# A change to a kernel

A Trainium2 kernel in raw Bass. Each change is traced through the code before it is run; then its result is given, and at the end why.

## The inputs

From the reference program:

~~~python
kernel_name = 'mk_conv_preact_d2_conv_nchw256_r2_e0f8a0'
~~~

The reference program's inputs, by name, type and shape:

~~~text
x: float32 [4, 128, 32, 32]
L0_conv_w_off: float32 [27, 128, 3, 3]
L0_conv_b_off: float32 [27]
L0_conv_weight: float32 [128, 128, 3, 3]
L0_conv_bias: float32 [128]
L0_conv_gamma: float32 [128]
L0_conv_beta: float32 [128]
L1_conv_w1: float32 [128, 128, 3, 3]
L1_conv_gamma1: float32 [128]
L1_conv_beta1: float32 [128]
L1_conv_w2: float32 [128, 128, 3, 3]
L1_conv_gamma2: float32 [128]
L1_conv_beta2: float32 [128]
~~~

## The kernel

This version passes the check below. Parts that the changes do not touch are left out, as marked.

~~~python
from contextlib import ExitStack
import concourse.bass as bass
from concourse import mybir
F32 = mybir.dt.float32
F32R = mybir.dt.float32r
I32 = mybir.dt.int32
ALU = mybir.AluOpType
ACT = mybir.ActivationFunctionType
AX = mybir.AxisListType
B, C, H, W = 4, 128, 32, 32
P = 128
K = 3
TAPS = K * K
HW = H * W
OFFC = 3 * TAPS
GRP = 32
EPS = 1e-5
BIG = 512
# ... lines 19 to 21 left out
KW = WR * WC
HALF = W // 2
COL0 = (0, W - WC)
PAIRS = (H + K - 1) // 2
CH = (PAIRS + 1) // 2
CHUNKS = B * CH
HAT = TAPS * (WR + WC)
HATS = 4
PATCHES = 4
OMROWS = 4 * CH
VSLOTS = 18
WROWS = 8
WGRPS = H // WROWS
SPECULATED = 3
# ... lines 36 to 38 left out
TR = P // W
NT = HW // P
TILES = B * NT
def build(nc, x, w_off, b_off, wd, bias, gamma, beta, w1, g1, be1, w2, g2, be2, out):
# ... lines 43 to 47 left out
    with ExitStack() as ctx:
        def sb(name, shape, dt=F32, of=None):
            return (of or ctx).enter_context(nc.sbuf_tensor(name, shape, dt))
        def sem(name):
            return ctx.enter_context(nc.semaphore(name))
        GN0, GN8, GN1, BN1, BN2 = range(5)
        xs = sb("xs", [P, B, HW])
        xb = sb("xb", [P, B, HW])
# ... lines 56 to 64 stand in the diff
        rowm = sb("rowm", [P, 2, TAPS, WR])
        vt = sb("vt", [P, 2, TAPS, KW])
        xtt = sb("xtt", [P, 2, NT, 2, P], F32R)
        patch = sb("patch", [KW, PATCHES, 4, 2, P], F32R)
        zpad = sb("zpad", [K * W, 2 * P])
        ident = sb("ident", [P, P])
# ... lines 71 to 83 left out
        far = sb("far", [GRP, B + 2])
# ... lines 85 to 88 left out
        mv = sb("mv", [P, 5, B, 2])
        nsm = sb("nsm", [P, 5, 10, B])
        tw = sb("tw", [P, 64])
        fold = [wscr[:, m * C * TAPS // 2:(m + 1) * C * TAPS // 2] for m in range(2)]
# ... lines 93 to 99 stand in the diff
            woffT = sb("woffT", [P, TAPS, P], F32R, own)
            wd_raw = sb("wd_raw", [P, C * TAPS], F32, own)
            omt = sb("omt", [GRP, 2, BIG], F32, own)
            omh = sb("omh", [GRP, 2, BIG], F32, own)
        with ExitStack() as own:
# ... lines 105 to 111 stand in the diff
            vany = sb("vany", [P, 2, 4, P], F32, own)
            sany = sb("sany", [P, 2, 4, P], F32, own)
            bxf = sb("bxf", [P, TAPS], F32, own)
            byf = sb("byf", [P, NT, TAPS * TR], F32, own)
            colf = sb("colf", [P, W], F32, own)
            rowj = sb("rowj", [P, NT], F32, own)
        r1 = sb("r1", [P, B, HW])
        PS = ctx.enter_context(nc.psum_tensor("PS", [P, 2 * B, BIG], F32))
# ... lines 120 to 128 stand in the diff
        woff_in, wd_in, w1_in, w2_in, vec_in, boff_in = (
            sem(n) for n in ("woff_in", "wd_in", "w1_in", "w2_in", "vec_in", "boff_in"))
        gps, consts, dch, pads, zeroed, tabs, tab_ok = (
            sem(n) for n in ("gps", "consts", "dch", "pads", "zeroed", "tabs", "tab_ok"))
        gn_in, gn_mean, gn_dev, gn_msq, gn_var, gn_std, gn_ok = (
            sem(n) for n in ("gn_in", "gn_mean", "gn_dev", "gn_msq", "gn_var", "gn_std", "gn_ok"))
        xhi_ok, xlo_ok, xn_ok = sem("xhi_ok"), sem("xlo_ok"), sem("xn_ok")
        xt_mm, xthi_ok, xtlo_ok, zpad_out = sem("xt_mm"), sem("xthi_ok"), sem("xtlo_ok"), sem("zpad_out")
# ... lines 137 to 156 stand in the diff
        rx_ok, f_scaled, f_act, f_sum, f_relu, out_done = (
            sem(n) for n in ("rx_ok", "f_scaled", "f_act", "f_sum", "f_relu", "out_done"))
        out_ok = [sem(f"out_ok{n}") for n in range(2 * B)]
        DVE_CHUNKS, POOL_CHUNKS = range(0, 2 * B, 2), range(1, 2 * B, 2)
        OUT_ORDER = (0, 2, 1, 4, 3, 6, 5, 7)
        v_bias, v_gamma, v_beta, v_g1, v_be1, v_g2, v_be2 = (vec[:, i:i + 1] for i in range(7))
        def order(n, b):
            return {GN0: min(b, 1), GN8: 2 + 2 * b, GN1: 3 + 2 * b, BN1: 2 + 2 * B, BN2: 3 + 2 * B}[n]
        IN_LOOP = [(n, b) for b in range(B - 1) for n in (GN8, GN1) if (n, b) != (GN1, B - 2)]
        def images(n, b):
            return slice(b, B if n == GN0 and b else b + 1)
        def group_sums(n, b):
# ... lines 169 to 176 stand in the diff
            return nsm[:, n, 9, b:b + 1]
        def inner(img, b):
            r = b % RING * ROWS + 1
            return img[:, r:r + H, 1:1 + W]
# ... lines 181 to 189 left out
        def square(a):
            return a.rearrange("p (h w) -> p h w", w=W)
        def pixels(b):
            r = (K + b * (H + K)) * W
            return xt[r:r + HW, :].rearrange("(k p) c -> p k c", p=P)
        def pairs(n):
            return 1 if n % CH == CH - 1 else 2
        def pair_no(n, u):
# ... lines 198 to 208 stand in the diff
            at = 4 * (n % CH) * GRP + ch + 2 * K
            m = omr[:, n // CH, :, :].rearrange("p j c -> p (j c)")[:, at:at + K * (GRP - K)]
            return m.rearrange("p (y c) -> p y c", y=K)[:, :, 0:K]
        def hat_rows(n):
# ... lines 213 to 215 left out
        def v_parts(n, u):
            s = 4 * (n % CH) + 2 * u
            if s == 16:
                parts = ((0, 0, 6, 16), (0, 6, 9, 0), (1, 0, 3, 17), (1, 3, 9, 1))
            elif s == 32:
# ... lines 221 to 231 stand in the diff
            b, r = m // (2 * CH), m % (2 * CH)
            return (b, r // 4, r % 4) if 0 <= b < B and r < 4 * WGRPS else None
        def ends_in(n):
            p = piece_at(n, 0)
            return p[0:2] if p and p[2] == len(PIECES) - 1 else None
# ... lines 237 to 242 stand in the diff
            for b in range(B):
                sp.dma_start(xs[:, b, :], x_v[:, b, :]).then_inc(x_in[b], 16)
            sp.dma_start(wraw[0][:, :], w1.rearrange(flat)).then_inc(w1_in, 16)
            sp.dma_start(wraw[1][:, :], w2.rearrange(flat)).then_inc(w2_in, 16)
# ... lines 247 to 249 left out
            for b in range(B + 1):
                r = b * (H + K) * W
                sp.dma_start(xt[r:r + K * W, :], zpad[:, :]).then_inc(zpad_out, 16)
# ... lines 253 to 290 left out
        def _(pool):
# ... lines 292 to 321 left out
            for i, arrived in enumerate((w1_in, w2_in)):
                pool.wait_ge(arrived, 16)
                n = C * TAPS
                for level in range(FOLDS):
                    src = wraw[i] if level == 0 else fold[i]
# ... lines 327 to 329 left out
            def distances(n):
                if n == 0:
                    pool.wait_ge(tab_ok, 2)
                if n % CH == 0:
                    pool.wait_ge(rep_in[n // CH], 48)
                if n >= HATS:
                    pool.wait_ge(vt_ok, n - HATS + 1)
                g.tensor_tensor(hat_rows(n).rearrange("p (y x r) -> p y x r", y=K, x=K),
                                om_at(n, 0).unsqueeze(3).to_broadcast([P, K, K, WR]),
                                rtab[:, :].unsqueeze(1).unsqueeze(1).to_broadcast([P, K, K, WR]), ALU.subtract).then_inc(hat_d, 1)
                g.tensor_tensor(hat_cols(n).rearrange("p (y x j) -> p y x j", y=K, x=K),
                                om_at(n, TAPS).unsqueeze(3).to_broadcast([P, K, K, WC]),
                                ctab[:, :, :].unsqueeze(1).to_broadcast([P, K, K, WC]), ALU.subtract).then_inc(hat_d, 1)
            def outer(n):
                if n % CH == 0:
                    pool.wait_ge(mask_ok, n // CH + 1)
                pool.wait_ge(hat_d, 2 * n + 2)
                pool.wait_ge(hat_ok, n + 1)
                if n >= 2:
                    pool.wait_ge(vt_ok, n - 1)
                g.tensor_tensor(rowm[:, n % 2, :, :].rearrange("p (y x) r -> p y x r", y=K),
                                hat_rows(n).rearrange("p (y x r) -> p y x r", y=K, x=K),
# ... lines 352 to 358 stand in the diff
                                .to_broadcast([P, TAPS, WR, WC]), ALU.mult).then_inc(vt_ok, 1)
            def add_y(b, h):
                pool.wait_ge(y_norm, b + 1)
                g.tensor_tensor(chunk(xs, 2 * b + h), chunk(xs, 2 * b + h), ychunk(2 * b + h), ALU.add).then_inc(x1_ok, 1)
# ... lines 363 to 369 left out
            for n in DVE_CHUNKS:
                pool.wait_ge(r1_ok, n + 1)
                g.tensor_tensor(ychunk(n), chunk(r1, n), chunk(xs, n), ALU.add).then_inc(rx_ok, 1)
# ... lines 373 to 376 left out
            g.tensor_tensor(ychunk(n), ychunk(n), chunk(xs, n), ALU.add).then_inc(out_ok[n], 1)
        @block.tensor
        def _(pe):
# ... lines 380 to 383 left out
            for k in range(TAPS):
                last = t.transpose(PS[:, 0, k * OFFC:(k + 1) * OFFC], v[:, k, :], ident[0:OFFC, 0:OFFC])
            last.then_inc(woff_t, 1)
            def turn_deformable(m):
# ... lines 388 to 390 left out
                for k in range(K * m, K * m + K):
                    last = t.transpose(PS[:, 1 + m, (k % K) * P:(k % K + 1) * P], v[:, k, :], ident[:, :])
                last.then_inc(wd_t, 1)
            def group_mean(n, b):
                pe.wait_ge(gn_in, order(n, b) + 1)
                t.matmul(group_sums(n, b)[0], (g16 if n == GN8 else g32)[:, :], mv[:, n, images(n, b), 0],
                         start=True, stop=True).then_inc(gn_mean, 1)
            def group_square(n, b):
                pe.wait_ge(gn_dev, order(n, b) + 1)
                t.matmul(group_sums(n, b)[1], (g16 if n == GN8 else g32)[:, :], nsm[:, n, 1, images(n, b)],
                         start=True, stop=True).then_inc(gn_msq, 1)
# ... lines 402 to 405 left out
            def turn_image(b):
# ... lines 407 to 411 left out
                for k in range(NT):
                    last = t.transpose(T_PS[b % 2][:, k, :], plain(b)[:, k * P:(k + 1) * P], ident[:, :])
                last.then_inc(xt_mm, 1)
            pe.wait_ge(woff_ok, 1)
            pe.wait_ge(pads, 6)
            for b in range(B):
                pe.wait_ge(xhi_ok, b + 1)
                for h in range(2):
                    if b >= 2:
                        pe.wait_ge(off_sum, 2 * b + h - 3)
                    for part, src in enumerate((xhi, xlo)):
                        if part:
                            pe.wait_ge(xlo_ok, b + 1)
                        for k in range(TAPS):
                            r = b % RING * ROWS + h * (H // 2) + k // K
                            last = t.matmul(OFF_PS[(2 * b + h) % 4], woffT[:, k, :], src[:, r:r + H // 2, k % K:k % K + W],
                                            start=(k == 0 and part == 0), stop=(k == TAPS - 1 and part == 1))
                            if (b, h, part, k) == (0, 0, 1, 4):
                                group_mean(GN0, 1)
                            if (b, h, part, k) == (0, 1, 0, 2):
# ... lines 432 to 479 stand in the diff
                    t.transpose(Q_PS[0:6, 0:P], tw[:, 0:6], ident[:, :]).then_inc(tern_tr, 1)
                else:
                    pe.wait_ge(tern_rd, 1)
                    t.matmul(Q_PS[:, P:P + 12], ones[0:6, :], tw[0:6, 8:20], start=True, stop=True).then_inc(tern_bc, 1)
            def turn_ternary(i):
                pe.wait_ge(tern_ok, i // K + 1)
                if i:
                    pe.wait_ge(q_ok, i)
                v = wraw[i // K][:, :].rearrange("o (c k) -> o k c", k=TAPS)
                for k in range(K):
# ... lines 490 to 514 stand in the diff
                if piece_at(n, 0):
# ... lines 516 to 528 stand in the diff
                for k in range(TAPS):
                    r = b % RING * ROWS + h * (H // 2) + k // K
                    last = t.matmul(PS[:, 2 * b + h, :], q[:, k, :], src[:, r:r + H // 2, k % K:k % K + W],
                                    start=(k == 0 and part == 0), stop=(k == TAPS - 1 and part == 1))
                if part:
                    last.then_inc(done, 1)
            for n in range(-2, SPECULATED):
                slot(n)
            pe.wait_ge(far_ok, 1)
            near = pe.value_load(fari[0:1, 0:1], min_val=0, max_val=1)
            with pe.If(near == 1):
                for n in range(SPECULATED, CHUNKS):
                    slot(n)
                conv_part(q1, 0, 0, 0, c1_mm)
                for piece in range(1, len(PIECES)):
# ... lines 544 to 565 stand in the diff
                            for j in range(NT):
                                if j % 4 == 0:
                                    pe.wait_ge(f_s, (it * NT + pt) * 2 + j // 4 + 1)
                                last = t.matmul(FO_PS[pt % 2], zany[:, j * P:(j + 1) * P], sany[:, j // 4, j % 4, :],
                                                start=(j == 0), stop=(j == NT - 1))
                            last.then_inc(f_mm, 1)
# ... lines 572 to 574 left out
                pe.wait_ge(gn_var, order(*IN_LOOP[-1]) + 1)
# ... lines 576 to 579 left out
                pe.wait_ge(q_ok, 2 * K)
# ... lines 581 to 598 left out
        def _(act):
# ... lines 600 to 612 left out
            def heads(n, b):
# ... lines 614 to 616 left out
                a.activation(inner(xhi, b), square(xs[:, b, :]), ACT.Identity, bias=shift_of(n, b),
                             scale=scale_of(n, b)).then_inc(xhi_ok, 1)
            def whole(n, b):
                a.activation(plain(b), xs[:, b, :], ACT.Identity, bias=shift_of(n, b),
                             scale=scale_of(n, b)).then_inc(xn_ok, 1)
            def normalise_y(b):
                act.wait_ge(gn_ok, order(GN8, b) + 1)
                a.activation(plain(b), plain(b), ACT.Identity, bias=shift_of(GN8, b),
                             scale=scale_of(GN8, b)).then_inc(y_norm, 1)
            def tail(n):
                act.wait_ge(off_mm, n + 1)
                if n >= 2:
                    act.wait_ge(off_sum, n - 1)
                a.activation(omt[:, n % 2, :], OFF_PS[n % 4][GRP:2 * GRP, :], ACT.Copy).then_inc(off_tail, 1)
            def pixels_hi(b):
# ... lines 632 to 634 left out
                a.activation(xtt[:, b % 2, :, 0, :], T_PS[b % 2], ACT.Copy).then_inc(xthi_ok, 1)
# ... lines 636 to 638 left out
                a.activation(v, v, ACT.Sigmoid).then_inc(mask_ok, 1)
            def hats(n):
                v = hat[:, n % HATS, :]
                act.wait_ge(hat_d, 2 * n + 2)
# ... lines 643 to 658 stand in the diff
                act.wait_ge(o_mm, len(PIECES) * (WGRPS * b + k + 1))
                a.activation(plain(b)[:, k * WROWS * W:(k + 1) * WROWS * W], O_PS, ACT.Identity, bias=v_bias).then_inc(y_ok, 1)
            def centre_weights(i):
                act.wait_ge(tern_th, 1)
                a.activation(wraw[i][:, :], wraw[i][:, :], ACT.Identity, bias=tw[:, 36 + i:37 + i]).then_inc(tern_c, 1)
            def copy_weights(i):
                act.wait_ge(q_t, i + 1)
                a.activation((q1, q2)[i // K][:, i % K * K:i % K * K + K, :],
                             Q_PS.rearrange("p (k o) -> p k o", k=K), ACT.Copy).then_inc(q_ok, 1)
            def beside(n):
                for b in range(B - 1):
                    if n == CH * (b + 1) + 5:
                        root(GN8, b)
                    if n == CH * (b + 1) + 6:
                        normalise_y(b)
                    if b < B - 2 and n == CH * (b + 2) + 3:
                        root(GN1, b)
                    if b < B - 2 and n == CH * (b + 2) + 4:
                        heads(GN1, b)
                    if b < B - 2 and n == CH * (b + 2) + 5:
# ... lines 679 to 703 stand in the diff
            for b in range(2, B):
                for h in range(2):
                    tail(2 * b - 4 + h)
                heads(GN0, b)
# ... lines 708 to 724 left out
            act.wait_ge(far_ok, 1)
            near = act.value_load(fari[0:1, 0:1], min_val=0, max_val=1)
            with act.If(near == 1):
# ... lines 728 to 730 left out
                act.wait_ge(y_ok, WGRPS * B)
                act.sem_inc(y_done, 1)
            with act.Else():
                act.wait_ge(vt_ok, SPECULATED + 4)
# ... lines 735 to 750 stand in the diff
                        it = b * TAPS + k
                        for j in range(NT):
                            act.wait_ge(f_zmm, it * NT + j + 1)
                            act.wait_ge(f_mm, it * NT)
                            a.activation(zany[:, j * P:(j + 1) * P], FZ_PS[j % 2], ACT.Copy).then_inc(f_z, 1)
                act.wait_ge(f_y, B * TAPS * NT + 2)
                act.sem_inc(y_done, 1)
# ... lines 758 to 785 left out
            for n in POOL_CHUNKS:
                a.activation(ychunk(n), PS[:, n, :], ACT.Identity, bias=shift_of(BN2, 0),
                             scale=scale_of(BN2, 0)).then_inc(f_act, 1)
# ... lines 789 to 792 left out
        def _(dve):
            d = nc.vector
            steps = [0]
            def link(ins):
                steps[0] += 1
                ins.then_inc(dch, 1)
                dve.wait_ge(dch, steps[0])
# ... lines 800 to 809 left out
            def deviation(n, b):
                s = small(n, b)
                dve.wait_ge(gn_mean, order(n, b) + 1)
                d.tensor_scalar(s[4], group_sums(n, b)[0], -1.0, None, ALU.mult)
                link(d.tensor_tensor(s[0], mv[:, n, images(n, b), 0], group_sums(n, b)[0], ALU.subtract))
                square_plus(s[1], s[0], mv[:, n, images(n, b), 1], s[3]).then_inc(gn_dev, 1)
            def variance(n, b):
                s = small(n, b)
                if n in (BN1, BN2):
                    var = mv[:, n, 0:1, 1]
                    d.tensor_scalar(s[4], mv[:, n, 0:1, 0], -1.0, None, ALU.mult)
                else:
                    dve.wait_ge(gn_msq, order(n, b) + 1)
                    var = group_sums(n, b)[1]
                d.tensor_scalar(s[2], var, EPS, None, ALU.add).then_inc(gn_var, 1)
# ... lines 825 to 837 left out
            def half_stats(n, b, h):
                src = xs[:, b, :] if n != GN8 else plain(b)
# ... lines 840 to 891 left out
            def ternary(i):
                dve.wait_ge(tern_b, i + 1)
                d.scalar_tensor_tensor(out=wraw[i][:, :], in0=wraw[i][:, :], scalar=tw[:, 32 + i:33 + i], in1=wscr[:, :],
                                       op0=ALU.is_gt, op1=ALU.subtract).then_inc(tern_ok, 1)
            def tern_step(step):
                if step < 4:
                    weights_extreme(step)
                elif step == 4:
                    weights_sums()
                elif step == 5:
                    weights_reduce()
                elif step == 6:
                    weights_thresholds()
                elif step < 11:
                    (below, ternary)[(step - 7) % 2]((step - 7) // 2)
            def largest(b):
                dve.wait_ge(off_t, 2 * b + 2)
                ins = d.tensor_reduce(far[:, b:b + 1], omr[0:GRP, b, 2:2 + H, 0:2 * TAPS], AX.XY, ALU.max,
                                      apply_absolute_value=True)
                if b == B - 1:
                    link(ins)
# ... lines 913 to 928 stand in the diff
                        dve.wait_ge(y_ok, WGRPS * b + 2)
                        half_stats(GN8, b, 0)
                for b in range(B - 1):
# ... lines 932 to 963 stand in the diff
            deviation(GN0, 0)
            variance(GN0, 0)
            scale_shift(GN0, 0)
            dve.wait_ge(woff_hi, 1)
            d.tensor_tensor(woffT[:, :, GRP:GRP + OFFC], PS[:, 0, 0:TAPS * OFFC].rearrange("p (k o) -> p k o", k=TAPS),
                            woffT[:, :, 0:OFFC], ALU.subtract).then_inc(woff_ok, 1)
# ... lines 970 to 982 left out
            link(d.tensor_copy(cf[:, 1:4], ci[:, 1:4]))
            variance(GN0, 1)
            link(d.scalar_tensor_tensor(out=cf[:, 0:1], in0=cf[:, 2:3], scalar=float(COL0[1]), in1=cf[:, 1:2],
                                        op0=ALU.mult, op1=ALU.subtract))
# ... lines 987 to 992 stand in the diff
                d.tensor_tensor(xtt[:, b % 2, :, 1, :], T_PS[b % 2], xtt[:, b % 2, :, 0, :], ALU.subtract).then_inc(xtlo_ok, 1)
            def offsets(n):
                dve.wait_ge(off_tail, n + 1)
                if n >= 2:
                    dve.wait_ge(off_t, n - 1)
                d.scalar_tensor_tensor(out=omh[:, n % 2, :], in0=OFF_PS[n % 4][0:GRP, :], scalar=boffc[:, 0:1],
                                       in1=omt[:, n % 2, :], op0=ALU.add, op1=ALU.add).then_inc(off_sum, 1)
                dve.wait_ge(off_sum, n + 1)
# ... lines 1001 to 1019 left out
            before = steps[0]
# ... lines 1021 to 1025 left out
            with dve.Else():
# ... lines 1027 to 1037 left out
                dve.wait_ge(f_pos, 3)
                for b in range(B):
# ... lines 1040 to 1046 left out
                    d.tensor_copy(m_, o[:, :, 2 * TAPS:OFFC, :]).then_inc(f_pos, 1)
                dve.wait_ge(f_pos, 3 + B)
                dve.wait_ge(vec_in, 7 * 16)
                for b in range(B):
                    d.memset(plain(b), 0.0).then_inc(f_pos, 1)
                dve.wait_ge(f_pos, 3 + 2 * B)
                for b in range(B):
                    d.tensor_scalar(plain(b), plain(b), v_bias, None, ALU.add).then_inc(f_pos, 1)
                dve.wait_ge(f_pos, 3 + 3 * B)
                dve.sem_inc(f_y, 2)
# ... lines 1057 to 1063 stand in the diff
                        def step(ins):
                            done[0] += 1
                            ins.then_inc(f_any, 1)
                            dve.wait_ge(f_any, it * 7 + 1 + done[0])
                        for j in range(NT):
                            if j >= 2:
# ... lines 1070 to 1077 stand in the diff
                            q_ = (colf[:, :] if n == W else rowj[:, :]).unsqueeze(1).unsqueeze(1).to_broadcast([P, NT, TR, n])
                            m0, m1 = (x_[:, :, :].rearrange("p (t a) w -> p t a w", a=TR) for x_ in m)
                            d.tensor_tensor(m0, p_, q_, ALU.subtract)
                            step(d.tensor_tensor(m1, q_, p_, ALU.subtract))
# ... lines 1082 to 1085 left out
                        for pt in range(NT):
                            for half in range(2):
# ... lines 1088 to 1090 left out
                                d.tensor_tensor(vany[:, half, :, :].rearrange("p j (a w) -> p j a w", w=W),
                                                r_.unsqueeze(3).to_broadcast([P, 4, TR, W]),
                                                c_.unsqueeze(1).to_broadcast([P, 4, TR, W]), ALU.mult).then_inc(f_v, 1)
                                dve.wait_ge(f_v, n + 2)
                                dve.wait_ge(f_mm, it * NT + pt)
# ... lines 1096 to 1181 left out
~~~

## The check

Each version is built for the chip and then run in the instruction-level simulator with its race detector on. The run must end, and the outputs must be finite and agree with the reference within bounds. A version can fail by a data race, a semaphore race, a deadlock, NaN or inf, wrong values, a read of memory that it has not written, or a refusal by the build. The simulator fills memory that was never written with NaN and refuses most reads of bytes that still belong to an earlier tile.

## Change 1, to the kernel above

~~~diff
--- before.py
+++ after.py
@@ -56,9 +56,11 @@
         xhi = sb("xhi", [P, RING * ROWS, PW], F32R)
         xlo = sb("xlo", [P, RING * ROWS, PW], F32R)
         wraw = [sb(f"wraw{i}", [P, C * TAPS]) for i in range(2)]
-        wscr = sb("wscr", [P, C * TAPS])
-        wdf = sb("wdf", [P, TAPS, P])
+        wdhi = sb("wdhi", [P, TAPS, P], F32R)
+        wdlo = sb("wdlo", [P, TAPS, P], F32R)
         q1 = sb("q1", [P, TAPS, P], F32R)
+        with ExitStack() as own:
+            wscr = sb("wscr", [P, C * TAPS], F32, own)
         q2 = sb("q2", [P, TAPS, P], F32R)
         omr = sb("omr", [P, B, OMROWS, GRP])
         hat = sb("hat", [P, HATS, HAT])
@@ -93,7 +95,8 @@
         with ExitStack() as own:
             shi = sb("shi", [KW, 2, TAPS * P], F32R, own)
             slo = sb("slo", [KW, 2, TAPS * P], F32R, own)
-            vals = sb("vals", [P, VSLOTS, TAPS, W], F32, own)
+            vhi = sb("vhi", [P, VSLOTS, TAPS, W], F32R, own)
+            vlo = sb("vlo", [P, VSLOTS, TAPS, W], F32R, own)
         with ExitStack() as own:
             sb("gap", [P, 2, 2, TAPS * P], F32, own)
             woff_raw = sb("woff_raw", [OFFC, C * TAPS], F32, own)
@@ -105,7 +108,7 @@
             omu = sb("omu", [P, B * H, GRP], F32, own)
             px, py, mask = (sb(n, [P, TILES, TAPS * TR], F32, own) for n in ("px", "py", "mask"))
             zany = sb("zany", [P, HW], F32, own)
-            xwin = sb("xwin", [P, 2, TR, W], F32, own)
+            xwin = sb("xwin", [P, 2, 2, TR, W], F32R, own)
             xnt = sb("xnt", [P, HW], F32, own)
             cols = [sb(f"cols{m}", [P, NT * TR, W], F32, own) for m in range(2)]
             rows = [sb(f"rows{m}", [P, NT * TR, NT], F32, own) for m in range(2)]
@@ -120,9 +123,9 @@
         OFF_PS = [PS[:, 4 + m, :] for m in range(4)]
         T_PS = [PS[:, 2 * m:2 * m + 2, :].rearrange("p a (k c) -> p (a k) c", c=P) for m in range(2)]
         S_PS = PS[0:KW, 0:3, :].rearrange("p a n -> p (a n)")
-        V_PS = PS[:, 3:5, 0:2 * TAPS * HALF]
-        O_PS = PS[:, 6, 0:WROWS * W]
-        Q_PS = PS[:, 7, 0:K * P]
+        V_PS = [PS[:, 3 + 2 * u:5 + 2 * u, 0:2 * TAPS * HALF] for u in range(2)]
+        O_PS = PS[:, 7, 0:WROWS * W]
+        Q_PS = PS[:, 2, P:P + K * P]
         FZ_PS = [PS[:, m, 0:P] for m in range(2)]
         FO_PS = [PS[:, 2 + m, 0:P] for m in range(2)]
         x_in = [sem(f"x_in{b}") for b in range(B)]
@@ -137,20 +140,20 @@
         xt_out = [sem(f"xt_out{b}") for b in range(B)]
         patch_in = [sem(f"patch_in{i}") for i in range(PATCHES)]
         woff_t, woff_hi, woff_ok = sem("woff_t"), sem("woff_hi"), sem("woff_ok")
-        wd_t, wd_ok = sem("wd_t"), sem("wd_ok")
+        wd_t, wd_hi, wd_ok = sem("wd_t"), sem("wd_hi"), sem("wd_ok")
         off_mm, off_tail, off_sum, off_t = (sem(n) for n in ("off_mm", "off_tail", "off_sum", "off_t"))
         rep_in = [sem(f"rep_in{b}") for b in range(B)]
         mask_ok, far_in, far_t, far_ok = (sem(n) for n in ("mask_ok", "far_in", "far_t", "far_ok"))
         hat_d, hat_a, hat_ok, rowm_ok, vt_ok = (sem(n) for n in ("hat_d", "hat_a", "hat_ok", "rowm_ok", "vt_ok"))
         s_mm, shi_ok, slo_ok = sem("s_mm"), sem("shi_ok"), sem("slo_ok")
-        v_mm, v0_ok, v1_ok = sem("v_mm"), sem("v0_ok"), sem("v1_ok")
+        v_mm, vhi_ok, vlo_ok = sem("v_mm"), sem("vhi_ok"), sem("vlo_ok")
         o_mm, y_ok, y_done = sem("o_mm"), sem("y_ok"), sem("y_done")
         tern_fold, tern_ex, tern_in, tern_tr, tern_rd, tern_bc, tern_th, tern_c, tern_b, tern_ok = (
             sem(n) for n in ("tern_fold", "tern_ex", "tern_in", "tern_tr", "tern_rd", "tern_bc", "tern_th",
                              "tern_c", "tern_b", "tern_ok"))
         q_t, q_ok = sem("q_t"), sem("q_ok")
-        f_om, f_pos, f_xn, f_xw, f_zmm, f_z, f_v, f_s, f_mm, f_y, f_any = (
-            sem(n) for n in ("f_om", "f_pos", "f_xn", "f_xw", "f_zmm", "f_z", "f_v", "f_s", "f_mm", "f_y", "f_any"))
+        f_om, f_pos, f_xn, f_xl, f_xw, f_zmm, f_z, f_v, f_s, f_mm, f_y, f_any = (
+            sem(n) for n in ("f_om", "f_pos", "f_xn", "f_xl", "f_xw", "f_zmm", "f_z", "f_v", "f_s", "f_mm", "f_y", "f_any"))
         y_norm, x1_ok = sem("y_norm"), sem("x1_ok")
         c1_mm, c2_mm = sem("c1_mm"), sem("c2_mm")
         r1_ok, r1hi_ok, r1lo_ok = sem("r1_ok"), sem("r1hi_ok"), sem("r1lo_ok")
@@ -169,8 +172,9 @@
             at = images(n, b)
             if n == GN0:
                 return PS[:, 6, at], PS[:, 6, B + at.start:B + at.stop]
-            col = K * P + 4 * (2 * b + (n == GN1))
-            return PS[:, 7, col:col + 1], PS[:, 7, col + 2:col + 3]
+            bank, col = (2, P) if (n, b) in IN_LOOP else (7, 0)
+            col += 4 * (2 * b + (n == GN1))
+            return PS[:, bank, col:col + 1], PS[:, bank, col + 2:col + 3]
         def scale_of(n, b):
             return nsm[:, n, 8, b:b + 1]
         def shift_of(n, b):
@@ -198,11 +202,6 @@
             return n // CH * PAIRS + 2 * (n % CH) + u
         def pairs_through(n):
             return pair_no(n, pairs(n) - 1) + 1
-        def copied(eng, n, u):
-            if u == 0:
-                eng.wait_ge(v0_ok, n + 1)
-            else:
-                eng.wait_ge(v1_ok, pair_no(n, u) - n)
         def patches_through(n):
             return sum(16 * 2 * pairs(m) for m in range(n % PATCHES, n + 1, PATCHES))
         def om_at(n, ch):
@@ -221,11 +220,12 @@
                 parts = ((0, 0, 6, 16), (1, 0, 3, 17))
             else:
                 slot = s % 16
-                return [(V_PS.rearrange("c e (x w) -> c e x w", w=HALF),
+                return [(V_PS[u].rearrange("c e (x w) -> c e x w", w=HALF),
                          lambda m: m[:, slot:slot + 2, :, :].rearrange("c s t (e w) -> c e (s t) w", e=2))]
-            return [(V_PS[:, :, (q * TAPS + t0) * HALF:(q * TAPS + t1) * HALF].rearrange("c e (x w) -> c e x w", w=HALF),
+            return [(V_PS[u][:, :, (q * TAPS + t0) * HALF:(q * TAPS + t1) * HALF].rearrange("c e (x w) -> c e x w", w=HALF),
                      lambda m, t0=t0, t1=t1, slot=slot: m[:, slot, t0:t1, :].rearrange("c t (e w) -> c e t w", e=2))
                     for q, t0, t1, slot in parts]
+        PARTS = ((0, 4), (4, TAPS))
         PIECES = ((8, 7), (6, 5, 4), (3, 2), (1, 0))
         def piece_at(n, place):
             m = 2 * n + place - 5
@@ -237,6 +237,7 @@
         PIECES_SPECULATED = sum(piece_at(n, place) is not None for n in range(SPECULATED) for place in range(2))
         assert PIECES_SPECULATED == 1
         TERN = SPECULATED
+        TURNS = [TERN + m for m in (11, 12, 13, 14, 15, 20)]
         block = ctx.enter_context(nc.Block())
         @block.sync
         def _(sp):
@@ -352,7 +353,7 @@
                                 om_at(n, 2 * TAPS).unsqueeze(3).to_broadcast([P, K, K, WR]), ALU.mult).then_inc(rowm_ok, 1)
                 pool.wait_ge(rowm_ok, n + 1)
                 if n >= 2:
-                    pool.wait_ge(s_mm, n - 1)
+                    pool.wait_ge(s_mm, 2 * n - 2)
                 g.tensor_tensor(vt[:, n % 2, :, :].rearrange("p t (r j) -> p t r j", r=WR),
                                 rowm[:, n % 2, :, :].unsqueeze(3).to_broadcast([P, TAPS, WR, WC]),
                                 hat_cols(n).rearrange("p (t j) -> p t j", t=TAPS).unsqueeze(2)
@@ -432,48 +433,52 @@
                                 group_square(GN0, 1)
                     last.then_inc(off_mm, 1)
                 turn_image(b)
-            def turn_weights_out(n):
+            def turn_weights_out(n, part):
                 pe.wait_ge(vt_ok, n + 1)
                 if n:
-                    pe.wait_ge(slo_ok, n)
+                    pe.wait_ge(slo_ok, 2 * n - 1 + part)
                 else:
                     pe.wait_ge(xtlo_ok, B)
-                for tap in range(TAPS):
+                for tap in range(*PARTS[part]):
                     last = t.transpose(S_PS[:, tap * P:(tap + 1) * P], vt[:, n % 2, tap, :], ident[:, :])
                 last.then_inc(s_mm, 1)
             def sample(n, u):
                 if u >= pairs(n):
                     return
-                pe.wait_ge(slo_ok, n + 1)
+                pe.wait_ge(slo_ok, 2 * n + 2)
                 pe.wait_ge(patch_in[n % PATCHES], patches_through(n))
-                if u:
-                    copied(pe, n, 0)
-                elif n:
-                    copied(pe, n - 1, pairs(n - 1) - 1)
+                before = [p for p in range(n) if pairs(p) > u]
+                if before:
+                    pe.wait_ge(vlo_ok, pair_no(before[-1], u) + 1)
+                elif n == 0:
+                    pe.wait_ge(off_sum, 2 * B)
                 hi, lo = (m[:, n % 2, :].rearrange("k (t q w) -> k q t w", t=TAPS, q=4) for m in (shi, slo))
                 for e in range(2):
                     m = 2 * u + e
                     at = (slice(None), slice(2 * u, 2 * u + 2), slice(None), slice(e * HALF, (e + 1) * HALF))
-                    t.matmul(V_PS[:, e, :], patch[:, n % PATCHES, m, 0, :], hi[at], start=True, stop=False)
-                    t.matmul(V_PS[:, e, :], patch[:, n % PATCHES, m, 0, :], lo[at], start=False, stop=False)
-                    last = t.matmul(V_PS[:, e, :], patch[:, n % PATCHES, m, 1, :], hi[at], start=False, stop=True)
+                    t.matmul(V_PS[u][:, e, :], patch[:, n % PATCHES, m, 0, :], hi[at], start=True, stop=False)
+                    t.matmul(V_PS[u][:, e, :], patch[:, n % PATCHES, m, 0, :], lo[at], start=False, stop=False)
+                    last = t.matmul(V_PS[u][:, e, :], patch[:, n % PATCHES, m, 1, :], hi[at], start=False, stop=True)
                 last.then_inc(v_mm, 1)
             def combine(b, k, piece):
                 if piece == 0:
-                    copied(pe, CH * b + 2 * k + 1, 1)
+                    pe.wait_ge(vlo_ok, pair_no(CH * b + 2 * k + 1, 1) + 1)
                     if (b, k) != (0, 0):
                         pe.wait_ge(y_ok, WGRPS * b + k)
                 if piece == 1:
-                    copied(pe, CH * b + 2 * k + 2, 0)
+                    pe.wait_ge(vlo_ok, pair_no(CH * b + 2 * k + 2, 0) + 1)
                 for tap in PIECES[piece]:
                     ky, kx = K - 1 - tap // K, tap % K
                     s = (WROWS * k + ky) % 16
-                    last = t.matmul(O_PS, wdf[:, K * ky + kx, :], vals[:, s:s + WROWS, tap, :],
-                                    start=(tap == TAPS - 1), stop=(tap == 0))
+                    hi, lo = (m[:, s:s + WROWS, tap, :] for m in (vhi, vlo))
+                    w = K * ky + kx
+                    t.matmul(O_PS, wdhi[:, w, :], hi, start=(tap == TAPS - 1), stop=False)
+                    t.matmul(O_PS, wdhi[:, w, :], lo, start=False, stop=False)
+                    last = t.matmul(O_PS, wdlo[:, w, :], hi, start=False, stop=(tap == 0))
                 last.then_inc(o_mm, 1)
             def far_turn():
                 pe.wait_ge(far_in, 1)
-                t.transpose(PS[0:1, 7, 0:GRP], far[:, B:B + 1], ident[0:GRP, 0:GRP]).then_inc(far_t, 1)
+                t.transpose(PS[0:1, 2, P:P + GRP], far[:, B:B + 1], ident[0:GRP, 0:GRP]).then_inc(far_t, 1)
             def tern_sums(step):
                 if step == 0:
                     pe.wait_ge(tern_in, 1)
@@ -490,25 +495,27 @@
                     last = t.transpose(Q_PS[:, k * P:(k + 1) * P], v[:, i % K * K + k, :], ident[:, :])
                 last.then_inc(q_t, 1)
             def beside(n):
-                for b in range(B - 1):
-                    if n == CH * (b + 1) + 3:
-                        group_mean(GN8, b)
-                    if n == CH * (b + 1) + 4:
-                        group_square(GN8, b)
-                    if b < B - 2 and n == CH * (b + 2) + 1:
-                        if b == 0:
-                            pe.wait_ge(q_ok, 2 * K)
-                        group_mean(GN1, b)
-                    if b < B - 2 and n == CH * (b + 2) + 2:
-                        group_square(GN1, b)
+                if n == 1:
+                    far_turn()
+                    return far_ok, 1
                 if n == TERN + 5:
                     tern_sums(0)
+                    return tern_rd, 1
                 if n == TERN + 6:
                     tern_sums(1)
-                if TERN + 10 <= n < TERN + 16:
-                    if n == TERN + 10:
-                        pe.wait_ge(gn_var, order(GN8, 0) + 1)
-                    turn_ternary(n - TERN - 10)
+                    return tern_th, 1
+                if n in TURNS:
+                    turn_ternary(TURNS.index(n))
+                    return q_ok, TURNS.index(n) + 1
+                for b in range(B - 1):
+                    for m, first in ((GN8, CH * (b + 1) + 3), (GN1, CH * (b + 2) + 1)):
+                        if (m, b) in IN_LOOP and n == first:
+                            group_mean(m, b)
+                            return gn_dev, order(m, b) + 1
+                        if (m, b) in IN_LOOP and n == first + 1:
+                            group_square(m, b)
+                            return gn_var, order(m, b) + 1
+                return None
             def slot(n):
                 if n >= 0:
                     sample(n, 0)
@@ -516,13 +523,18 @@
                     combine(*piece_at(n, 0))
                 if n >= 0:
                     sample(n, 1)
+                used = None
+                if n >= 0 and n + 1 < CHUNKS:
+                    pe.wait_ge(slo_ok, 2 * n + 4)
+                    used = beside(n)
                 if n + 2 < CHUNKS:
-                    turn_weights_out(n + 2)
-                if n == 1:
-                    far_turn()
-                beside(n)
+                    turn_weights_out(n + 2, 0)
                 if piece_at(n, 1):
                     combine(*piece_at(n, 1))
+                if n + 2 < CHUNKS:
+                    if used:
+                        pe.wait_ge(*used)
+                    turn_weights_out(n + 2, 1)
             def conv_part(q, b, h, part, done):
                 src, ready = ((xhi, xhi_ok), (xlo, xlo_ok))[part] if done is c1_mm else ((xhi, r1hi_ok), (xlo, r1lo_ok))[part]
                 pe.wait_ge(ready, B + b + 1 if done is c1_mm else 2 * b + h + 1 + (h == 0))
@@ -544,22 +556,24 @@
                     combine(B - 1, WGRPS - 1, piece)
                 conv_part(q1, 0, 0, 1, c1_mm)
             with pe.Else():
-                t.matmul(O_PS, wdf[:, 0, :], vals[:, 0:WROWS, TAPS - 1, :], start=False, stop=True).then_inc(o_mm, 1)
-                pe.wait_ge(shi_ok, SPECULATED + 2)
+                t.matmul(O_PS, wdhi[:, 0, :], vhi[:, 0:WROWS, TAPS - 1, :], start=False, stop=True).then_inc(o_mm, 1)
+                pe.wait_ge(shi_ok, 2 * SPECULATED + 4)
                 pe.wait_ge(vt_ok, SPECULATED + 4)
                 n = SPECULATED - 1 + PATCHES
                 pe.wait_ge(patch_in[n % PATCHES], patches_through(n))
                 pe.sem_inc(v_mm, B * PAIRS - pairs_through(SPECULATED - 1))
-                pe.sem_inc(s_mm, CHUNKS - SPECULATED - 2)
+                pe.sem_inc(s_mm, 2 * (CHUNKS - SPECULATED - 2))
                 for b in range(B):
                     with pe.Fori(0, TAPS) as k:
                         it = b * TAPS + k
                         for j in range(NT):
-                            pe.wait_ge(f_xw, it * NT + j + 1)
+                            pe.wait_ge(f_xw, (it * NT + j + 1) * 2)
                             pe.wait_ge(f_z, it * NT + j + 1)
-                            t.matmul(FZ_PS[j % 2], xwin[:, j % 2, :, :].rearrange("p r w -> p (r w)"),
-                                     wdf[:, bass.ds(k, 1), :].rearrange("p k o -> p (k o)"),
-                                     start=True, stop=True).then_inc(f_zmm, 1)
+                            n = (lambda w: w[:, bass.ds(k, 1), :].rearrange("p k o -> p (k o)"))
+                            win = [xwin[:, part, j % 2, :, :].rearrange("p r w -> p (r w)") for part in range(2)]
+                            t.matmul(FZ_PS[j % 2], win[0], n(wdhi), start=True, stop=False)
+                            t.matmul(FZ_PS[j % 2], win[1], n(wdhi), start=False, stop=False)
+                            t.matmul(FZ_PS[j % 2], win[0], n(wdlo), start=False, stop=True).then_inc(f_zmm, 1)
                         for pt in range(NT):
                             pe.wait_ge(f_z, (it + 1) * NT + 2)
                             pe.wait_ge(f_y, it * NT + pt + 1)
@@ -643,16 +657,19 @@
                 a.activation(v, v, ACT.Abs).then_inc(hat_a, 1)
                 act.wait_ge(hat_a, n + 1)
                 a.activation(v, v, ACT.Relu, scale=-1.0, bias=1.0).then_inc(hat_ok, 1)
-            def weights_hi(n):
-                act.wait_ge(s_mm, n + 1)
+            def weights_hi(n, part):
+                act.wait_ge(s_mm, 2 * n + part + 1)
                 if n >= 2:
                     act.wait_ge(v_mm, pairs_through(n - 2))
-                a.activation(shi[:, n % 2, :], S_PS[:, 0:TAPS * P], ACT.Copy).then_inc(shi_ok, 1)
-            def sampled(n):
-                act.wait_ge(v_mm, pair_no(n, 0) + 1)
-                for src, places in v_parts(n, 0):
-                    last = a.activation(places(vals), src, ACT.Copy)
-                last.then_inc(v0_ok, 1)
+                lo, hi = (P * tap for tap in PARTS[part])
+                a.activation(shi[:, n % 2, lo:hi], S_PS[:, lo:hi], ACT.Copy).then_inc(shi_ok, 1)
+            def sampled_hi(n, u):
+                if u >= pairs(n):
+                    return
+                act.wait_ge(v_mm, pair_no(n, u) + 1)
+                for src, places in v_parts(n, u):
+                    last = a.activation(places(vhi), src, ACT.Copy)
+                last.then_inc(vhi_ok, 1)
             def output(b, k):
                 if k == 0:
                     act.wait_ge(xt_mm, b + 1)
@@ -679,25 +696,28 @@
                         whole(GN1, b)
                 if n in (TERN + 7, TERN + 8):
                     centre_weights(n - TERN - 7)
-                if TERN + 10 <= n < TERN + 16:
-                    copy_weights(n - TERN - 10)
             def slot(n):
                 if n >= 0:
-                    sampled(n)
+                    sampled_hi(n, 0)
                 if n + 4 < CHUNKS:
                     hats(n + 4)
                 if ends_in(n):
                     output(*ends_in(n))
+                if n in TURNS:
+                    copy_weights(TURNS.index(n))
+                if n >= 0:
+                    sampled_hi(n, 1)
                 if n + 2 < CHUNKS:
-                    weights_hi(n + 2)
+                    weights_hi(n + 2, 0)
+                    weights_hi(n + 2, 1)
                 beside(n)
             root(GN0, 0)
             heads(GN0, 0)
             whole(GN0, 0)
             for m in range(K):
                 act.wait_ge(wd_t, m + 1)
-                a.activation(wdf[:, K * m:K * m + K, :], PS[:, 1 + m, 0:K * P].rearrange("p (k o) -> p k o", k=K),
-                             ACT.Copy).then_inc(wd_ok, 1)
+                a.activation(wdhi[:, K * m:K * m + K, :], PS[:, 1 + m, 0:K * P].rearrange("p (k o) -> p k o", k=K),
+                             ACT.Copy).then_inc(wd_hi, 1)
             root(GN0, 1)
             heads(GN0, 1)
             whole(GN0, 1)
@@ -735,16 +755,17 @@
                 act.wait_ge(hat_d, 2 * SPECULATED + 10)
                 act.wait_ge(o_mm, PIECES_SPECULATED + 1)
                 act.sem_inc(hat_ok, CHUNKS - SPECULATED - 4)
-                act.wait_ge(shi_ok, SPECULATED + 2)
-                act.wait_ge(slo_ok, SPECULATED + 1)
-                copied(act, SPECULATED - 1, 0)
-                copied(act, SPECULATED - 1, 1)
+                act.wait_ge(shi_ok, 2 * SPECULATED + 4)
+                act.wait_ge(slo_ok, 2 * SPECULATED + 4)
+                act.wait_ge(vlo_ok, pairs_through(SPECULATED - 1))
                 for q in range(4):
                     a.activation(omu[q * GRP:(q + 1) * GRP, :, :].rearrange("p (b h) c -> p b (h c)", b=B),
                                  omr[0:GRP, :, 2:2 + H, :].rearrange("p b h c -> p b (h c)"), ACT.Copy).then_inc(f_om, 1)
                 act.sem_inc(f_z, 2)
                 for b in range(B):
-                    act.wait_ge(f_xw, b * TAPS * NT) if b else None
+                    act.wait_ge(f_xw, b * TAPS * NT * 2) if b else None
+                    a.activation(inner(xhi, 0), square(xs[:, b, :]), ACT.Identity, bias=shift_of(GN0, b),
+                                 scale=scale_of(GN0, b)).then_inc(f_xn, 1)
                     a.activation(xnt[:, :], xs[:, b, :], ACT.Identity, bias=shift_of(GN0, b),
                                  scale=scale_of(GN0, b)).then_inc(f_xn, 1)
                     with act.Fori(0, TAPS) as k:
@@ -913,16 +934,19 @@
                     d.tensor_reduce(far[:, B:B + 1], far[:, 0:B], AX.X, ALU.max).then_inc(far_in, 1)
             def reach():
                 dve.wait_ge(far_t, 1)
-                link(d.tensor_reduce(far[0:1, B + 1:B + 2], PS[0:1, 7, 0:GRP], AX.X, ALU.max))
+                link(d.tensor_reduce(far[0:1, B + 1:B + 2], PS[0:1, 2, P:P + GRP], AX.X, ALU.max))
                 d.tensor_scalar(fari[0:1, 0:1], far[0:1, B + 1:B + 2], float(REACH), None, ALU.is_le).then_inc(far_ok, 1)
-            def weights_lo(n):
-                dve.wait_ge(shi_ok, n + 1)
-                d.tensor_tensor(slo[:, n % 2, :], S_PS[:, 0:TAPS * P], shi[:, n % 2, :], ALU.subtract).then_inc(slo_ok, 1)
-            def sampled(n):
-                dve.wait_ge(v_mm, pair_no(n, 1) + 1)
-                for src, places in v_parts(n, 1):
-                    last = d.tensor_copy(places(vals), src)
-                last.then_inc(v1_ok, 1)
+            def weights_lo(n, part):
+                dve.wait_ge(shi_ok, 2 * n + part + 1)
+                lo, hi = (P * tap for tap in PARTS[part])
+                d.tensor_tensor(slo[:, n % 2, lo:hi], S_PS[:, lo:hi], shi[:, n % 2, lo:hi], ALU.subtract).then_inc(slo_ok, 1)
+            def sampled_lo(n, u):
+                if u >= pairs(n):
+                    return
+                dve.wait_ge(vhi_ok, pair_no(n, u) + 1)
+                for src, places in v_parts(n, u):
+                    last = d.tensor_tensor(places(vlo), src, places(vhi), ALU.subtract)
+                last.then_inc(vlo_ok, 1)
             def beside(n):
                 for b in range(B):
                     if n == CH * b + 8:
@@ -932,32 +956,36 @@
                     if n == CH * (b + 1) + 2:
                         dve.wait_ge(y_ok, WGRPS * b + WGRPS)
                         image_stats(GN8, b, halves=(1,))
-                    if n == CH * (b + 1) + 3:
-                        deviation(GN8, b)
-                    if n == CH * (b + 1) + 4:
-                        variance(GN8, b)
                     if n == CH * (b + 1) + 5:
                         scale_shift(GN8, b, v_gamma, v_beta)
                     if b < B - 2:
                         if n == CH * (b + 2):
                             stats_x1(b)
-                        if n == CH * (b + 2) + 1:
-                            deviation(GN1, b)
-                        if n == CH * (b + 2) + 2:
-                            variance(GN1, b)
                         if n == CH * (b + 2) + 3:
                             scale_shift(GN1, b)
                         if n == CH * (b + 2) + 6:
                             tails(GN1, b)
-                if TERN <= n < TERN + 11:
+                if TERN <= n < TERN + 11 and n not in (TERN + 5, TERN + 6):
                     tern_step(n - TERN)
-            def slot(n):
-                if 0 <= n + 1 < CHUNKS:
-                    weights_lo(n + 1)
-                if n >= 0 and pairs(n) == 2:
-                    sampled(n)
+            def sums_read(n):
                 if n == 1:
                     reach()
+                if n in (TERN + 5, TERN + 6):
+                    tern_step(n - TERN)
+                for b in range(B - 1):
+                    for m, first in ((GN8, CH * (b + 1) + 3), (GN1, CH * (b + 2) + 1)):
+                        if (m, b) in IN_LOOP and n == first:
+                            deviation(m, b)
+                        if (m, b) in IN_LOOP and n == first + 1:
+                            variance(m, b)
+            def slot(n):
+                if n >= 0:
+                    sampled_lo(n, 0)
+                    sums_read(n)
+                    sampled_lo(n, 1)
+                if n + 2 < CHUNKS:
+                    weights_lo(n + 2, 0)
+                    weights_lo(n + 2, 1)
                 beside(n)
             dve.wait_ge(x_in[0], 16)
             image_stats(GN0, 0)
@@ -987,6 +1015,10 @@
             scale_shift(GN0, 1)
             d.tensor_scalar(ctab[:, :, :], ctab[:, :, :], cf[:, 0:1], None, ALU.add).then_inc(tab_ok, 1)
             d.tensor_scalar(rtab[:, :], rtab[:, :], cf[:, 3:4], None, ALU.subtract).then_inc(tab_ok, 1)
+            for m in range(K):
+                dve.wait_ge(wd_hi, m + 1)
+                d.tensor_tensor(wdlo[:, K * m:K * m + K, :], PS[:, 1 + m, 0:K * P].rearrange("p (k o) -> p k o", k=K),
+                                wdhi[:, K * m:K * m + K, :], ALU.subtract).then_inc(wd_ok, 1)
             tails(GN0, 1)
             def pixels_lo(b):
                 dve.wait_ge(xthi_ok, b + 1)
@@ -1057,7 +1089,9 @@
                 dve.sem_inc(f_v, 1)
                 dve.sem_inc(f_any, 1)
                 for b in range(B):
-                    dve.wait_ge(f_xn, b + 1)
+                    dve.wait_ge(f_xn, 2 * b + 2)
+                    d.tensor_tensor(inner(xlo, 0), square(xnt[:, :]), inner(xhi, 0), ALU.subtract).then_inc(f_xl, 1)
+                    dve.wait_ge(f_xl, b + 1)
                     with dve.Fori(0, TAPS) as k:
                         it = b * TAPS + k
                         done = [0]
@@ -1070,8 +1104,9 @@
                                 dve.wait_ge(f_zmm, it * NT + j - 1)
                             else:
                                 dve.wait_ge(f_mm, it * NT)
-                            d.tensor_copy(xwin[:, j % 2, :, :].rearrange("p r w -> p (r w)"),
-                                          xnt[:, j * P:(j + 1) * P]).then_inc(f_xw, 1)
+                            for part, src in enumerate((xhi, xlo)):
+                                d.tensor_copy(xwin[:, part, j % 2, :, :],
+                                              src[:, 1 + j * TR:1 + (j + 1) * TR, 1:1 + W]).then_inc(f_xw, 1)
                         at = (slice(None), slice(b * NT, (b + 1) * NT), bass.ds(k * TR, TR))
                         for m, pos, n in ((cols, px, W), (rows, py, NT)):
                             p_ = pos[at].unsqueeze(3).to_broadcast([P, NT, TR, n])
~~~

### Trace

1. The diff, in order.
- `wdf` becomes `wdhi`/`wdlo` (F32R). `wscr` moves into a scoped stack just before `q2`, so the two share bytes.
- `vals` becomes `vhi`/`vlo`. `xwin` gains a part dimension.
- `V_PS` becomes two pairs (banks 3-4, 5-6), `O_PS` goes to bank 7, `Q_PS` to bank 2 columns 128-511.
- New semaphores `wd_hi`, `vhi_ok`, `vlo_ok`, `f_xl`.
- Apart from GN0, `group_sums` uses bank 2 for `IN_LOOP` and bank 7 otherwise. `copied` is removed. `PARTS` and `TURNS` are added.
- Pool waits `s_mm` 2n-2. PE `turn_weights_out`, `sample`, `combine`, `far_turn`, `beside` and `slot` are rewritten.
- The far branch of PE, ACT and DVE is recounted. ACT gets split weights and `sampled_hi`; DVE gets `sampled_lo`, `sums_read` and `wdlo`.

2. `wscr` and `q2` are each 128*9*4 = 4608 B. Can `q2` be written while `wscr` is live? The first `q2` write is `copy_weights(3)`, behind `q_t` 4. PE raised that after `tern_ok` i//K+1 = 2, which is `ternary(1)`, the last printed reader of `wscr`. The fold and below steps precede it. Ordered.

3. Space. `wdlo` adds 4608 B and the overlay saves 4608 B. `vhi`+`vlo` are 2*20736 B, with `shi`+`slo` 18432 B: 59904 B. The far scope holds 16384+13824+4096+2048+4096+8192+2048+4096+4096+about 1350, some 60.2 KB, and grows by 1024 B. That scope was already the largest, so net growth is about 1 KiB. The total cannot be formed from the printed lines.

4. Overlay of `omh`: it ends 22016 B after `gap`, so its last 1280 B meet `vlo` slots 0 and 1. The writer is DVE after `vhi_ok`, which follows `sample`'s `off_sum` 2B. The reader that raises `off_t` is left out; DVE itself waits `off_t` 8 in `largest(3)`, and `reach` at slot 1 depends on that. The place of the `largest(3)` call is left out. `far_in` has to be raised before `reach` in either version.

5. `wd_ok` now comes from DVE. Is there a cycle? ACT raises `wd_hi` before `root(GN0, 1)`. DVE reaches its loop after `variance(GN0, 1)`, whose `gn_msq` PE supplies in (b,h,part,k)=(0,1,...), ahead of `turn_image(0)`. DVE then raises 3, the old total. No cycle shows.

6. S_PS split. Taps 0-3 are exactly bank 0 (512 fp32); taps 4-8 are bank 1 and bank 2 columns 0-127. Chunk m part p waits `slo_ok` 2m-1+p: m=1 gives 1 and 2, m=35 gives 69 and 70. Each is the release of the same part of chunk m-1. ACT waits `s_mm` 2n+part+1 and DVE `shi_ok` 2n+part+1. Pool's 2n-2 is both parts of chunk n-2. All agree.

7. Can bank 2 be shared safely by `Q_PS`, sums and S_PS part 1? Before `beside`, PE waits `slo_ok` 2n+4, so both readers of chunk n+1 have finished. Between `beside` and part 1 only bank 0 (part 0) and `O_PS` are written, and then `pe.wait_ge(*used)` holds part 1. Slots: far 1; sums 8, 9; `TURNS` 14,15,16,17,18,23; GN8 12/13, 21/22, 30/31; GN1 19/20, 28/29. None coincide, so the early returns drop nothing. Whether `tern_rd` and `tern_th` are raised after the last PSUM read lies in lines left out.

8. Does the new waiting deadlock? At slot 14 ACT runs `sampled_hi(14, 0)`, then `copy_weights(0)`. PE reaches that transpose after `sample(14, 1)`, which needs `vlo_ok` of chunk 13 and `slo_ok` 32 (chunk 15, made in slot 13). DVE waits for `vhi` of (14,1), which ACT gives after its copy. PE's place-1 combine may need `y_ok`, and `output` precedes the copy on ACT. At slot 12 DVE does `sampled_lo(12,0)`, then `deviation`; `gn_in` came from `beside(11)`, whose y image 0 ended in slot 10. `reach` in slot 1 needs PE past `slo_ok` 6, given in DVE slot 0. Progress holds.

9. Samples. For u=0, the wait is on the pair of chunk n-1; for u=1, on the last chunk that has two pairs, for example n=9 looks at chunk 7, pair number 15, `vlo_ok` 16. At n=0 `off_sum` 8 frees banks 4-6, and `xtlo_ok` frees bank 3. Ring reuse, for instance at k=1: sample(6,0) fills slots 8, 9, while piece 3 reads from 10; u=1 comes after that combine. `vlo` lags `vhi`, and both follow `v_mm`.

10. Far branch. `xhi`/`xlo` image 0 are read by the window copies behind `f_xn` 2b+2 and `f_xl`. `f_xw` counts 2 per j; PE waits (it*8+j+1)*2. The `xwin` reuse wait on `f_zmm` stays. ACT's next image waits b*144, after all window copies. `s_mm` is 10+62=72, enough for Pool's 68. The dummy matmul reads `vhi` slots 0-7, filled by chunks 0 and 1. FO_PS bank 2 against the later ternary sums turns on lines left out, though DVE's `tern_in` would follow its own work.

11. Bank 7 after the loop. Sums for (GN1,2) now share a bank with `O_PS`, where the last `output(3, 3)` reads; earlier `O_PS` was in bank 6. Is `group_mean(GN1, 2)` ordered after that ACT read? It waits `gn_in` 8 from the stats of x1 image 2, which does not by itself imply `y_ok` 16. The Trainium skill's PSUM page says same-bank access by two engines at one time is an error, different columns included. ACT raises `y_done` after `y_ok` 16 for code past the branch, but the waits on it stand in lines left out. Nothing printed shows the pair unordered. Open.

12. Operands. `sampled_lo` reads one PSUM tensor and one SBUF tensor on DVE with three free dimensions, as Pool's multiplications have. Matmuls pair F32R with F32R, N 256 or 128. Each three-matmul group starts once and ends once in its bank.

13. Weighing: the counters, slots and ring agree throughout. The riskiest new access is the bank 2 sharing, closed by `pe.wait_ge(slo_ok, 2 * n + 4)` and `pe.wait_ge(*used)`. The remaining doubt is bank 7 after the loop, a possible race. The forecast is that the version passes.

Verdict before the run: it passes the check (chance of passing: 69 in 100).

### Result

The version failed with a data race.

~~~text
PsumBankConflict: PSUM bank conflict (core 0): PE WRITE(PS) and the earlier Activation READ(PS) both use PSUM bank 7, partitions 0-31, and nothing orders them: the earlier instruction is Activation instruction #299 and engine PE is only synchronized with Activation instructions through #298.
Prior Instruction I-4661 : ACT Activation wait:S[o_mm]>=64 out=[dt.float32@xb_set+3840:[[4096, 128], [1, 256]]] in=[dt.float32@PS_set+3584:[[4096, 128], [1, 256]], dt.float32@vec_set:[[8, 128], [1, 1]], 1, 0] func=ActivationFunctionType.Identity  update:S[y_ok]++1
Current Instruction I-3681 :  PE Matmult wait:S[gn_in]>=8 out=[dt.float32@PS_set+3604:[[4096, 128], [1, 1]]] in=[dt.float32@mv_set+20:[[40, 128], [2, 1]], dt.float32@g32_set:[[128, 128], [1, 128]]] start_tensor_calc=True stop_tensor_calc=True tile_size=(128, 128) tile_position=(0, 0)  update:S[gn_mean]++1
~~~

## Trying a fix

Step 11 names this fault: PE's `group_mean(GN1, 2)`, waiting `gn_in` 8 and writing at bank 7 column 5, races ACT #299, the `output(3, 3)` read behind `o_mm` 64. PE needs `y_done` 1 first, which both branches raise; `y_ok` 16 would miss the far branch.

~~~diff
--- before.py
+++ after.py
@@ -394,4 +394,6 @@
                 last.then_inc(wd_t, 1)
             def group_mean(n, b):
+                if (n, b) == (GN1, B - 2):
+                    pe.wait_ge(y_done, 1)
                 pe.wait_ge(gn_in, order(n, b) + 1)
                 t.matmul(group_sums(n, b)[0], (g16 if n == GN8 else g32)[:, :], mv[:, n, images(n, b), 0],
~~~

ACT raises `y_done` after waiting for all 16 `y_ok`, so the new wait orders PE behind #299. The later sums in bank 7 follow it on PE, and DVE's reads follow `gn_mean`. PE has issued every combine before this call, so no cycle shows. No space changes. The risks are a left-out ACT wait for this sum ahead of `y_done`, and a second fault in the far branch's use of bank 2. Chance of passing: 82 in 100.

The patched version passed the check.

The patch cures the fault: PE's `gn_in` wait now follows `y_done`, and the check passes; it was not run on a chip. It gives up any overlap of that sum with work before `y_done`. The cause says "bank 7 column 5", but 3604 - 3584 = 20, so the column is 20. The forecast's "PE has issued every combine before this call" guesses at left-out lines, and its "all 16 `y_ok`" holds in the near branch only.

## Why change 1 failed

The Trainium skill's PSUM page gives the rule: two engines in one bank and quadrant collide even at disjoint columns. Here the sum's column even lies inside the columns 0-255 that `O_PS` covers. Before the change, `O_PS` in bank 6 and these sums in bank 7 were kept apart by bank. If the two accesses overlap on a chip, the page says that it raises a collision error, and ACT's read may return wrong data.

The trace in hindsight. Step 11 named the pair, the bank and the missing order, yet ended "Nothing printed shows the pair unordered. Open.", and step 13 turned that into a pass. It left room for an unseen `y_done` wait to order the matmul. The printed code pointed the other way: PE's only printed `y_ok` wait, in `combine`, tops out at 4 * 3 + 3 = 15, PE's own `o_mm` increments tell it nothing about ACT's read, and the move from bank 6 to bank 7 created a need that the old code never had.

Step 8 also misquotes a count: `sample(14, 1)` waits `slo_ok` 2 * 14 + 2 = 30; the 32 is the separate wait in `slot` before `beside(14)`. The progress argument survives that. Step 12 is loose as well: the sampling matmuls into `V_PS` have N = 2 * 9 * 16 = 288, and the group in `O_PS` is 27 matmuls that start at tap 8 and stop at tap 0, not a group of three. Neither slip bears on the failure.

To carry over. When a change moves a PSUM buffer into a bank that another user already holds, list every access to that bank, read or write, that another engine makes in the same quadrants. Find what orders each pair, directly or through another semaphore. Look beyond the loop too, since a reuse wait inside it may stop one short of the last read, as here.
